# A change to a kernel

A Trainium2 kernel in raw Bass for eight cores. Each change is traced through the code before it is run; then its result is given, and at the end why.

## The inputs

From the reference program:

~~~python
kernel_name = 'mk_xattn_ffn_d4_seqx_r8_2d1d85'
~~~

The reference program's inputs, by name, type and shape, before any split over the cores:

~~~text
x: float32 [16, 64, 512]
ctx_4096: float32 [16, 64, 512]
mask_BxSxS2_ff0: float32 [16, 64, 64]
mask_1x1xSxS2_ff0: float32 [1, 1, 64, 64]
L0_xattn_Wq_w: float32 [512, 512]
L0_xattn_Wq_b: float32 [512]
L0_xattn_Wk_w: float32 [512, 512]
L0_xattn_Wk_b: float32 [512]
L0_xattn_fn_w: float32 [512]
L0_xattn_qn_w: float32 [512]
L0_xattn_kn_w: float32 [512]
L0_ffn_base_W: float32 [512, 512]
L0_ffn_gate_W: float32 [28, 512]
L0_ffn_lora_A: float32 [28, 8, 512]
L0_ffn_lora_B: float32 [28, 512, 8]
L1_xattn_wq: float32 [512, 4096]
L1_xattn_wk: float32 [512, 1024]
L1_xattn_wv: float32 [512, 1024]
L1_xattn_wo: float32 [4096, 512]
L1_ffn_weight_packed: int32 [8192, 16]
L1_ffn_weight_scale: float16 [8192, 1]
L1_ffn_weight_var_mask: bool [8192]
L1_ffn_bias: float32 [512]
L2_xattn_Wq: float32 [4096, 512]
L2_xattn_Wk: float32 [1024, 512]
L2_xattn_Wv: float32 [1024, 512]
L2_xattn_Wo: float32 [512, 4096]
L2_xattn_q_norm_w: float32 [128]
L2_xattn_k_norm_w: float32 [128]
L2_ffn_router_w: float32 [4, 512]
L2_ffn_A: float32 [4, 16, 512]
L2_ffn_B: float32 [4, 512, 16]
L3_xattn_Wq: float32 [512, 4096]
L3_xattn_Wk: float32 [512, 512]
L3_xattn_Wv: float32 [512, 512]
L3_xattn_Wo: float32 [4096, 512]
L3_ffn_W_base: float32 [512, 512]
L3_ffn_b_base: float32 [512]
L3_ffn_A_w: float32 [16, 512]
L3_ffn_B_w: float32 [512, 16]
L3_ffn_router_w: float32 [8, 512]
L3_ffn_cores: float32 [8, 16, 16]
~~~

## The kernel

This version passes the check below. Parts that the changes do not touch are left out, as marked.

~~~python
from contextlib import ExitStack
import concourse.bass as bass
import numpy as np
from concourse import mybir
F32 = mybir.dt.float32
F32R = mybir.dt.float32r
F16 = mybir.dt.float16
I32 = mybir.dt.int32
U32 = mybir.dt.uint32
U8 = mybir.dt.uint8
ALU = mybir.AluOpType
ACT = mybir.ActivationFunctionType
AX_X = mybir.AxisListType.X
P = 128
CORES = 8
B, S, D = 16, 64, 512
BPC = B // CORES
KC = D // P
HD = 128
HEADS = 32
GH = 4
GROUPS = HEADS // GH
NEG = -1.0e30
NKV = 8 * HD
C_BLK, C_COS, C_SIN, C_IOTA, C_END = 0, 128, 256, 384, 416
LAYERS = ("L1", "L2", "L3")
LAG_Q, LAG_S, LAG_P, LAG_O = 1, 2, 3, 4
STEPS = GROUPS + LAG_O
class Ffn:
    def __init__(self, name, phase, base, bias, experts, rank, mix, scale):
        self.name, self.phase, self.base, self.bias, self.experts, self.rank = name, phase, base, bias, experts, rank
        self.mix, self.scale = mix, scale
        self.wide = experts * rank
        self.chunks = 2 if self.wide > P else 1
        self.chunk = self.wide // self.chunks if self.chunks > 1 else P
        self.down = (rank if mix else self.wide) + experts
# ... lines 37 to 39 left out
F3 = Ffn("F3", 7, True, True, 8, 16, True, 2.0)
FFNS = {f.name: f for f in (F0, F1, F2, F3)}
VALUE_STEPS = (1, 2)
def layer_blocks(lay):
    out = []
    for i in range(STEPS):
        if i < GROUPS:
            out.append((lay, "q", i))
        if lay == "L3" and i == 0:
            out += [("L3", "k", "x"), ("L3", "v", "x")]
        if lay == "L2" and i in VALUE_STEPS:
            out.append(("L2", "v", VALUE_STEPS.index(i)))
        if 0 <= i - LAG_O:
            out.append((lay, "o", i - LAG_O))
    return out
STREAM = [("L0", "k"), ("L0", "q"), ("L1", "k", 0), ("L1", "k", 1), ("L1", "v", 0), ("F0", "base"), ("L1", "v", 1)] + layer_blocks("L1")
STREAM += [("L2", "k", 0), ("F1", "base"), ("L2", "k", 1)] + layer_blocks("L2")
STREAM += [("L3", "k", "ctx"), ("L3", "v", "ctx")] + layer_blocks("L3") + [("F3", "base")]
def weight_of(block):
    return block[:2] if block[0] == "L3" and block[1] != "q" and block[1] != "o" else block
WEIGHTS = list(dict.fromkeys(weight_of(b_) for b_ in STREAM if b_[0] != "F1"))
F1_BLOCK = STREAM.index(("F1", "base"))
RING, HIGH = 10, 4
ROWS_IN = 6
PLAIN_QUERIES = 4
SPLIT_OUTPUTS = {"L1": (), "L2": (4, 5, 6), "L3": (4, 5, 6, 7)}
def native(block):
    if block[1] == "q":
        return block[0] == "L0" or block[2] < PLAIN_QUERIES
    if block[1] == "o":
        return block[2] not in SPLIT_OUTPUTS[block[0]]
    return block[1] == "base" or block[2:] == ("x",) or block[0] in ("L0", "L1") or block[:2] == ("L2", "v")
SPLITTED = [b_ for b_ in STREAM if not native(b_)]
SPLIT_AT = {("L1", i_): ("L1", "q", i_ + 2) for i_ in range(PLAIN_QUERIES - 2, GROUPS - 2)}
SPLIT_AT.update({(lay_, i_): (lay_, "q", i_ + PLAIN_QUERIES) for lay_ in ("L2", "L3") for i_ in range(GROUPS - PLAIN_QUERIES)})
SPLIT_AT.update({(lay_, g_): (lay_, "o", g_) for lay_ in ("L2", "L3") for g_ in (4, 5, 6)})
SPLIT_AT.update({("L1", 8): ("L2", "k", 0), ("L1", 9): ("L2", "k", 1), ("L2", 8): ("L3", "k", "ctx"), ("L2", 9): ("L3", "v", "ctx")})
SPLIT_AT["L3", 8] = ("L3", "o", 7)
BLOCK = KC * D
DENSE = [b_ for b_ in STREAM if b_[1] in ("k", "q", "v")]
GATES = ["F0", "F2", "F3"]
for f_, before_ in (("F0", ("L1", "v", 0)), ("F2", ("L3", "k", "ctx")), ("F3", ("L3", "q", GROUPS - 1))):
    DENSE.insert(DENSE.index(before_) + 1, (f_, "gate"))
SPLIT_PHASES = [2, 4, 6]
TURNS = [("x", 0), ("L0", "k"), ("L0", "q"), ("x", 1), ("L1", "k", 0), ("x", 2), ("L1", "k", 1)]
TURNS += [("L1", "q", g_) for g_ in range(GROUPS)]
TURNS += [("x", 3), ("L2", "k", 0), ("x", 4), ("L2", "k", 1)] + [("L2", "q", g_) for g_ in range(GROUPS)]
TURNS += [("x", 5), ("L3", "k", "ctx"), ("x", 6), ("L3", "q", 0), ("L3", "k", "x")] + [("L3", "q", g_) for g_ in range(1, GROUPS)] + [("x", 7)]
NORMED = [d_ for d_ in DENSE if d_[0] == "L2" and d_[1] in "kq"]
ROWS = [t_ for t_ in TURNS if t_[0] in ("L0", "L1", "L2", "L3")]
ROTATED = [t_ for t_ in ROWS if t_[0] == "L1"]
POOL_ADDS = [("L1", "k", 1)] + [("L1", "q", g_) for g_ in range(LAG_O, GROUPS)]
GROUP_USES = {lay_: [(lay_, g_) for g_ in range(GROUPS)] for lay_ in LAYERS}
SCORES = ["L0"] + GROUP_USES["L1"] + GROUP_USES["L2"] + GROUP_USES["L3"] + ["F3"]
PTURNS = ["L0", "F0"] + GROUP_USES["L1"] + GROUP_USES["L2"] + ["F2"] + GROUP_USES["L3"] + ["F3"]
OUTS = GROUP_USES["L1"] + GROUP_USES["L2"] + GROUP_USES["L3"]
SPLIT_OUTS = [u_ for u_ in OUTS if u_[1] in SPLIT_OUTPUTS[u_[0]]]
SUMS = ["L0", "F0", "L1", "F1", "L2", "F2", "L3", "F3"]
def build(nc, a, out):
    with ExitStack() as ctx:
        def sb(name, cols, dt=F32):
            return ctx.enter_context(nc.sbuf_tensor(name, [P, cols], dt))
        def sem(name):
            return ctx.enter_context(nc.semaphore(name))
        o_banks = ctx.enter_context(nc.psum_tensor("o_banks", [P, 2 * 512], F32))
        bank = [ctx.enter_context(nc.psum_tensor(f"bank{i}", [P, 512], F32)) for i in range(6)]
        dense_bank, turn_bank, score_bank, pt_bank, sum_bank = bank[0:2], bank[2], bank[3], bank[4], bank[5]
        o_by_batch = o_banks[:, :].rearrange("p (b f) -> p b f", b=BPC)[:, :, 0:256]
        x = sb("x", D)
        xn = sb("xn", D)
        xT, cT = [[sb(f"{n}_{p}", KC * P, F32R)[:, :].rearrange("p (c r) -> p c r", c=KC) for p in ("hi", "lo")] for n in ("xT", "cT")]
        ring, low = [], []
        for i in range(RING):
            with nc.sbuf_tensor(f"w_ring{i}", [P, BLOCK], F32) as loaded_block:
                ring.append(loaded_block)
            low.append(sb(f"w_low{i}", BLOCK, F32R))
        high = [sb(f"w_high{i}", BLOCK, F32R) for i in range(HIGH)]
        l0_rows = sb("l0_rows", 2 * D)
        c_nat, feat = l0_rows[:, 0:D], l0_rows[:, D:2 * D]
        x32 = c_nat
        gate_w = sb("gate_w", KC * F0.down)
        identity, cst = sb("identity", P), sb("cst", C_END)
        bias_rows = {"F1": sb("bias_F1", D), "F3": sb("bias_F3", D)}
        row_in = bias_rows["F1"][0:ROWS_IN, :]
        cT32 = sb("cT32", KC * P)[:, :].rearrange("p (c r) -> p c r", c=KC)
        m1, m2 = sb("m1", 4 * S), sb("m2", 4 * S)
        with nc.sbuf_tensor("up_F0", [P, 2 * D], F32) as up_f0:
            up = {"F0": up_f0}
        oT_lo = [sb(f"oT_lo{i}", GH * P, F32R)[:, :].rearrange("p (h r) -> p h r", h=GH) for i in range(2)]
        up.update({"F2": sb("up_F2", D), "F3": sb("up_F3", D)})
        cores = sb("cores", P)
        rows = [sb(f"rows{i}", D) for i in range(2)]
        rope_a, rope_b = sb("rope_a", D), sb("rope_b", D)
        squares, bk_row = rope_b, rope_a[:, :]
        kT = [sb(f"kT{i}", NKV) for i in range(2)]
        v = [sb(f"v{i}", NKV) for i in range(2)]
        qT = [sb(f"qT{i}", GH * P) for i in range(2)]
        s_sb = sb("s_sb", 512)
        probs = [sb(f"probs{i}", 512) for i in range(2)]
        pT = [sb(f"pT{i}", 512) for i in range(2)]
        xT32 = probs[0][:, :].rearrange("p (c r) -> p c r", c=KC)
        oT, oT_hi = [], []
        for i in range(2):
            with nc.sbuf_tensor(f"oT{i}", [P, GH * P], F32) as whole_output:
                oT.append(whole_output[:, :].rearrange("p (h r) -> p h r", h=GH))
            oT_hi.append(sb(f"oT_hi{i}", GH * P, F32R)[:, :].rearrange("p (h r) -> p h r", h=GH))
        hm = sb("hm", 2 * P)
        mT = sb("mT", P)
        packed, scale16, mask_words = sb("packed", 2 * D, I32), sb("scale16", 2 * D, F16), sb("mask_words", D // 2, I32)
        nib, scales = up["F0"][:, :].bitcast(I32), l0_rows[:, :]
        mask8 = mask_words[:, :].bitcast(U8)
        small = sb("small", 192)
        idx8 = sb("idx8", 8, U32)
        ident = identity[:, :]
        blk = cst[:, C_BLK:C_BLK + P]
        iota = cst[:, C_IOTA:C_IOTA + 32]
        stats, mv, rstd = small[:, 0:6], small[:, 6:8], small[:, 8:9]
        mx, sm, rc = small[:, 12:16], small[:, 16:20], small[:, 20:24]
        ss, rn = small[:, 24:28], small[:, 28:32]
        feat_ss, feat_r = small[:, 32:33], small[:, 33:34]
        ss0 = {"q": small[:, 34:35], "k": small[:, 35:36]}
        r0 = {"q": small[:, 36:37], "k": small[:, 37:38]}
        eps5, eps6, eps_q = small[:, 9:10], small[:, 10:11], small[:, 11:12]
        qk_w = small[:, 48:52]
        lg, top8, idxf = small[:, 56:88], small[:, 88:96], small[:, 96:98]
        gate_d, gate_e, gate_a, gate_r = [small[:, 98 + i:99 + i] for i in range(4)]
        norm_w, tables = small[:, 162:163], small[:, 164:188]
        fn_t, _, _, qn_t, kn_t, norms = [tables.rearrange("p (c r) -> p r c", r=ROWS_IN)[:, i, :] for i in range(ROWS_IN)]
        gates, gates2 = small[:, 104:132], small[:, 132:160]
        s_x, s_ctx, s_ident, s_cst, s_rows = sem("x_loaded"), sem("ctx_loaded"), sem("ident_loaded"), sem("cst_loaded"), sem("rows_loaded")
        s_up0, s_f1, s_up, s_gate = sem("up_F0_loaded"), sem("f1_loaded"), sem("up_loaded"), sem("gate_loaded")
        s_mask, s_bias = sem("masks_loaded"), [sem("bias_F1_loaded"), sem("bias_F3_loaded")]
        s_out = sem("out_stored")
        loaded = [sem(f"loaded{i}") for i in range(RING)]
        f1_ready = sem("f1_ready")
        w_hi, w_lo = sem("w_hi"), sem("w_lo")
        dense_full, dense_free = sem("dense_full"), [sem(f"dense_free{i}") for i in range(2)]
        rows_ready, turn_full, turn_free = sem("rows_ready"), sem("turn_full"), sem("turn_free")
        ctx_turned, ctx_plain, ctx_hi, ctx_lo, feat_turned = sem("ctx_turned"), sem("ctx_plain"), sem("ctx_hi"), sem("ctx_lo"), sem("feat_turned")
        tables_full, tables_ready = sem("tables_full"), sem("tables_ready")
        rows_spread, bk_copied, k_biased = sem("rows_spread"), sem("bk_copied"), sem("l0_k_biased")
        xn_ready, x_added, sum_full = sem("xn_ready"), sem("x_added"), sem("sum_full")
        s_full, s_free, s_shift, s_exp = sem("scores_full"), sem("scores_free"), sem("scores_shifted"), sem("scores_exp")
        p_ready, pt_full, pt_ready = sem("probs_ready"), sem("pt_full"), sem("pt_ready")
        o_full, o_copied, o_lo, wo_done = sem("o_full"), sem("o_copied"), sem("o_lo"), sem("wo_done")
        squared, act_step, eps_ready = sem("squared"), sem("act_step"), sem("eps_ready")
        var_x, root_x, var_heads, root_heads, root_l0 = sem("var_x"), sem("root_x"), sem("var_heads"), sem("root_heads"), sem("root_l0")
        x_half, x_hi, x_lo, x_plain = sem("x_half_turned"), sem("x_hi"), sem("x_half_lo"), sem("x_plain")
        rotated = sem("rotated")
        feat_ready, bias_added, mx_ready = sem("feat_ready"), sem("bias_added"), sem("mixed_ready")
        gate_in, gate_out = sem("gate_in"), sem("gate_out")
        zeroed, norm_ready = sem("zeroed"), sem("norm_ready")
        dve_step = sem("dve_step")
        def nth(uses, use):
            return uses.index(use) + 1
        def slot_loads(n):
            return len([m for m in range(n + 1) if m % RING == n % RING and m != F1_BLOCK])
        def at(*block_):
            return STREAM.index(block_)
        def summed(name):
            if name in LAYERS:
                return wo_done, nth(OUTS, (name, GROUPS - 1))
            return sum_full, nth([u for u in SUMS if u not in LAYERS], name)
        def used(n):
            block_ = STREAM[n]
            if block_[1] == "o":
                return wo_done, nth(OUTS, (block_[0], block_[2]))
            if block_[1] == "base":
                return summed(block_[0])
            return dense_full, nth(DENSE, block_)
        HALVES = [slice(0, BLOCK // 2), slice(BLOCK // 2, BLOCK)]
        def high_area(n):
            return high[SPLITTED.index(STREAM[n]) % HIGH][:, :]
        def low_area(n):
            return low[n % RING][:, :]
        def by_chunk(area):
            return area.rearrange("p (c n) -> p c n", c=KC)
        def heads(ap):
            return ap.rearrange("p (h d) -> p h d", h=GH)
        def turned(ap):
            return ap.rearrange("p (c r) -> p c r", r=P)
        x_banks = (turn_bank, pt_bank)
        def l3_rows(of):
            return [(b if of == "x" else 1 - b, slice(b * S, (b + 1) * S)) for b in range(BPC)]
        def plain_x_ready(phase, j):
            return (turn_free, nth(TURNS, ("x", phase))) if j else (x_plain, phase + 1)
        spread = {"fn": o_banks[:, D:2 * D], "bk": sum_bank[:, :]}
        def split_in(lay, i):
            return [at(*SPLIT_AT[lay, i])] if (lay, i) in SPLIT_AT else []
        def last_group(lay):
            return lay, GROUPS - 1
        def phase_of(use):
            return SUMS.index(use if use in SUMS else use[0])
        def scored(use):
            return s_full, nth(SCORES, use)
        block = ctx.enter_context(nc.Block())
        @block.sync
        def _(sp):
            sp.dma_start(x[:, :], a["x"]).then_inc(s_x, 16)
            sp.dma_start(c_nat, a["ctx"]).then_inc(s_ctx, 16)
            for n, name in enumerate(STREAM):
                if name == ("L1", "k", 0):
                    sp.dma_start(cst[:, :], a["cst"]).then_inc(s_cst, 16)
# ... lines 243 to 253 left out
                if name == ("L1", "o", 2):
                    sp.dma_start(up["F2"][:, :], a["upF2"]).then_inc(s_up, 16)
                    sp.dma_start(up["F3"][:, :], a["upF3"]).then_inc(s_up, 16)
                    sp.dma_start(cores[:, :], a["cores"]).then_inc(s_up, 16)
                if name in (("L1", "q", 7), ("L3", "q", 4)):
                    f = F2 if name[0] == "L1" else F3
                    sp.wait_ge(dense_full, nth(DENSE, ((F0 if f is F2 else F2).name, "gate")))
                    sp.dma_start(gate_w[:, 0:KC * f.down], a["g" + f.name]).then_inc(s_gate, 16)
                if name == ("L1", "o", 3):
                    sp.wait_ge(rows_spread, 3)
                    sp.dma_start(bias_rows["F1"][:, :], a["biasF1"].partition_broadcast(P)).then_inc(s_bias[0], 16)
                    sp.dma_start(bias_rows["F3"][:, :], a["biasF3"].partition_broadcast(P)).then_inc(s_bias[1], 16)
                if n == F1_BLOCK:
                    continue
                if n >= RING:
                    sp.wait_ge(*used(n - RING))
                sp.dma_start(ring[n % RING][:, :], a["w"][WEIGHTS.index(weight_of(name))]).then_inc(loaded[n % RING], 16)
            sp.wait_ge(x_added, nth(SUMS, "F3"))
            sp.dma_start(out, x[:, :]).then_inc(s_out, 16)
            sp.wait_ge(s_out, 16)
        @block.gpsimd
        def _(pool):
            pool.memset(eps5, 1e-5)
            pool.memset(eps6, 1e-6)
            pool.memset(eps_q, D * 1e-6).then_inc(eps_ready, 1)
            pool.memset(hm[:, :], 0.0).then_inc(zeroed, 1)
            for use in POOL_ADDS:
                m = ROWS.index(use)
                pool.wait_ge(rotated, nth(ROTATED, use))
                pool.wait_ge(turn_full, nth(TURNS, ROWS[m - 2]))
                nc.gpsimd.tensor_tensor(rows[m % 2][:, :], rope_a[:, :], rope_b[:, :], ALU.add).then_inc(rows_ready, 1)
            for f in (F1, F3):
                pool.wait_ge(xn_ready, f.phase + 1)
                pool.wait_ge(s_bias[f is F3], 16)
                nc.gpsimd.tensor_tensor(x[:, :], x[:, :], bias_rows[f.name][:, :], ALU.add).then_inc(bias_added, 1)
        @block.scalar
        def _(act):
            def high_half(n, j):
                m = SPLITTED.index(STREAM[n])
                if j == 0:
                    act.wait_ge(loaded[n % RING], 16 * slot_loads(n))
                if j == 0 and m >= HIGH:
                    act.wait_ge(*used(STREAM.index(SPLITTED[m - HIGH])))
                half = HALVES[j]
                nc.scalar.activation(high_area(n)[:, half], ring[n % RING][:, half], ACT.Copy).then_inc(w_hi, 1)
            def high_w(n):
                high_half(n, 0)
                high_half(n, 1)
            steps = [0]
            def chain(ins):
                steps[0] += 1
                ins.then_inc(act_step, 1)
                act.wait_ge(act_step, steps[0])
            def root(dst, src, scale, eps, done):
                chain(nc.scalar.activation(dst, src, ACT.Ln, scale=scale, bias=eps))
                nc.scalar.activation(dst, dst, ACT.Exp, scale=-0.5).then_inc(done, 1)
            def norm_x(phase):
                act.wait_ge(var_x, phase + 1)
                root(rstd, mv[:, 1:2], 1.0, eps5, root_x)
            def norm_heads(use):
                act.wait_ge(var_heads, nth(NORMED, use))
                root(rn, ss, 1.0 / HD, eps5, root_heads)
            def by_half(area, j):
                return area[:, j * 2:j * 2 + 2, :]
            def x_turned(phase, j):
                if j == 0:
                    act.wait_ge(x_half, phase + 1)
                else:
                    act.wait_ge(turn_full, nth(TURNS, ("x", phase)))
                return turned(x_banks[j][:, 0:2 * P])
            def high_x(phase):
                act.wait_ge(*plain_x_ready(phase, 1))
                nc.scalar.activation(xT[0], turned(x32), ACT.Copy).then_inc(x_hi, 1)
            def plain_x(phase):
                for j in range(2):
                    src = x_turned(phase, j)
                    dst = xT32 if phase == 0 else turned(x32)
                    nc.scalar.activation(by_half(dst, j), src, ACT.Copy).then_inc(turn_free if j else x_plain, 1)
            def copy_turned(use, dst, src, scale=1.0):
                act.wait_ge(turn_full, nth(TURNS, use))
                nc.scalar.activation(dst, src, ACT.Copy, scale=scale).then_inc(turn_free, 1)
            def turned_keys(lay, j):
                use = (lay, "k", j)
                src = heads(turn_bank[:, :])
                if lay != "L3":
                    if lay == "L2":
                        act.wait_ge(norm_ready, 1)
                    copy_turned(use, heads(kT[LAYERS.index(lay)][:, j * D:(j + 1) * D]), src, norm_w if lay == "L2" else 1.0)
                    return
                act.wait_ge(*scored(last_group("L1")))
                act.wait_ge(turn_full, nth(TURNS, use))
                dst = kT[0][:, :].rearrange("p (h b k) -> p h b k", h=4, b=BPC)
                for i, (b, place) in enumerate(l3_rows(j)):
                    ins = nc.scalar.activation(dst[:, :, b, place], src[:, :, i * S:(i + 1) * S], ACT.Copy)
                ins.then_inc(turn_free, 1)
            def values(lay, j):
                use = (lay, "v", j)
                n = DENSE.index(use)
                act.wait_ge(dense_full, n + 1)
                src = dense_bank[n % 2]
                if lay == "L3":
                    act.wait_ge(o_full, nth(OUTS, last_group("L1")))
                    for b, place in l3_rows(j):
                        ins = nc.scalar.activation(v[0][place, b * D:(b + 1) * D], src[place, :], ACT.Copy)
                else:
                    ins = nc.scalar.activation(v[LAYERS.index(lay)][:, j * D:(j + 1) * D], src[:, :], ACT.Copy)
                ins.then_inc(dense_free[n % 2], 1)
            def square_heads(use):
                n = DENSE.index(use)
                act.wait_ge(dense_full, n + 1)
                act.wait_ge(rows_ready, ROWS.index(use))
                nc.scalar.activation(squares[:, :], dense_bank[n % 2][:, :], ACT.Square).then_inc(squared, 1)
            def exp_scores(use, width, scale, total=None):
                act.wait_ge(s_shift, nth(SCORES, use))
                sv = s_sb[:, 0:width]
                if total is None:
                    nc.scalar.activation(sv, sv, ACT.Exp, scale=scale).then_inc(s_exp, 1)
                else:
                    nc.scalar.activation(sv, sv, ACT.Exp, scale=scale, accum_out=total).then_inc(s_exp, 1)
            def copy_probs(use, width=512, rows_=P, scale=1.0):
                n = PTURNS.index(use)
                act.wait_ge(pt_full, n + 1)
                if n >= 2 and PTURNS[n - 2] in OUTS:
                    act.wait_ge(o_full, nth(OUTS, PTURNS[n - 2]))
                elif n >= 2:
                    act.wait_ge(*summed(PTURNS[n - 2]))
                nc.scalar.activation(pT[n % 2][0:rows_, 0:width], pt_bank[0:rows_, 0:width], ACT.Copy, scale=scale).then_inc(pt_ready, 1)
            def copy_o(use):
                n = OUTS.index(use)
                act.wait_ge(o_full, n + 1)
                if n >= 2:
                    act.wait_ge(wo_done, n - 1)
                dst = (oT_hi if use in SPLIT_OUTS else oT)[n % 2].rearrange("p h (b r) -> p b h r", b=BPC)
                nc.scalar.activation(dst, o_by_batch.rearrange("p b (h r) -> p b h r", h=GH), ACT.Copy).then_inc(o_copied, 1)
            nc.scalar.preload_act_table_set("natural_log_exp_and_others")
            act.dma_start(row_in, a["rows"]).then_inc(s_rows, 16)
# ... lines 390 to 392 left out
            act.wait_ge(tables_full, 1)
            nc.scalar.activation(tables, score_bank[:, 0:KC * ROWS_IN], ACT.Copy).then_inc(tables_ready, 1)
            act.wait_ge(ctx_turned, 1)
            nc.scalar.activation(cT32, turned(o_banks[:, 0:D]), ACT.Copy).then_inc(ctx_plain, 1)
            plain_x(0)
            nc.scalar.activation(squares[:, :], c_nat, ACT.Square, accum_out=feat_ss).then_inc(squared, 1)
            act.wait_ge(squared, 1)
            root(feat_r, feat_ss, 1.0 / D, eps6, root_l0)
            act.wait_ge(ctx_plain, 1)
            nc.scalar.activation(cT[0], cT32, ACT.Copy).then_inc(ctx_hi, 1)
            act.wait_ge(rows_spread, 2)
            nc.scalar.activation(bk_row, spread["bk"], ACT.Copy).then_inc(bk_copied, 1)
            def l0_rows_of(j):
                return rows[ROWS.index(("L0", j)) % 2][:, :]
# ... lines 407 to 411 left out
            act.wait_ge(dense_full, nth(DENSE, ("L0", "q")))
            nc.scalar.activation(l0_rows_of("q"), dense_bank[DENSE.index(("L0", "q")) % 2][:, :], ACT.Copy).then_inc(rows_ready, 1)
            act.wait_ge(rows_ready, nth(ROWS, ("L0", "q")))
            act.sem_inc(dense_free[DENSE.index(("L0", "q")) % 2], 1)
# ... lines 416 to 425 left out
            def ffn(f, between=None):
                act.wait_ge(gate_in, ("F0", "F2", "F3").index(f.name) + 1)
                if f.mix:
                    nc.scalar.activation(gates[:, 0:f.experts], gates[:, 0:f.experts], ACT.Exp, accum_out=gate_a).then_inc(gate_out, 1)
                else:
                    nc.scalar.activation(gate_e, gate_d, ACT.Exp).then_inc(gate_out, 1)
                if between:
                    between()
                copy_probs(f.name, f.chunks * P, f.chunk, 1.0 if f.mix else f.scale)
                if f.mix:
                    act.wait_ge(s_full, nth(SCORES, f.name))
                    nc.scalar.activation(mT[:, :], score_bank[:, 0:P], ACT.Copy, scale=f.scale).then_inc(mx_ready, 1)
            def copy_queries(use):
                n = OUTS.index(use)
                if n >= 2:
                    act.wait_ge(*scored(OUTS[n - 2]))
                copy_turned((use[0], "q", use[1]), qT[n % 2][:, :].rearrange("p (b h r) -> p h b r", b=BPC, h=GH),
                            turn_bank[:, :].rearrange("p (h b r) -> p h b r", h=GH, b=BPC))
# ... lines 444 to 536 left out
            norm_x(6)
            plain_x(6)
            values("L3", "ctx")
            high_x(6)
            attend("L3")
            norm_x(7)
            plain_x(7)
            ffn(F3)
        @block.vector
        def _(dve):
            steps = [0]
            def mark(ins):
                steps[0] += 1
                ins.then_inc(dve_step, 1)
                return steps[0]
            def chain(ins):
                dve.wait_ge(dve_step, mark(ins))
            def low_w(n):
                m = SPLITTED.index(STREAM[n])
                dve.wait_ge(w_hi, 2 * m + 2)
                nc.vector.tensor_tensor(low_area(n), ring[n % RING][:, :], high_area(n).bitcast(F32), ALU.subtract).then_inc(w_lo, 1)
            def low_x(phase):
                dve.wait_ge(x_hi, SPLIT_PHASES.index(phase) + 1)
                nc.vector.tensor_tensor(xT[1], turned(x32), xT[0].bitcast(F32), ALU.subtract).then_inc(x_lo, 1)
            def layer_norm(phase, between=None):
                chain(nc.vector.bn_stats(stats, x[:, :]))
                nc.vector.bn_aggr(mv, stats).then_inc(var_x, 1)
                if between:
                    between()
                dve.wait_ge(root_x, phase + 1)
                if phase >= 1:
                    dve.wait_ge(turn_full, nth(TURNS, ("x", phase - 1)))
                nc.vector.tensor_scalar(xn[:, :], x[:, :], mv[:, 0:1], rstd, ALU.subtract, ALU.mult).then_inc(xn_ready, 1)
            def add_sum(name, biases=0):
                if biases:
                    dve.wait_ge(bias_added, biases)
                dve.wait_ge(*summed(name))
                nc.vector.tensor_tensor(x[:, :], sum_bank[:, :], x[:, :], ALU.add).then_inc(x_added, 1)
                dve.wait_ge(x_added, nth(SUMS, name))
            def rows_of(use):
                n = ROWS.index(use)
                if n >= 1:
                    dve.wait_ge(rows_ready, n)
                if n >= 2:
                    dve.wait_ge(turn_full, nth(TURNS, ROWS[n - 2]))
                return rows[n % 2][:, :]
            def rope(use):
                n = DENSE.index(use)
                if use not in POOL_ADDS:
                    dst = rows_of(use)
                dve.wait_ge(rows_ready, ROWS.index(use))
# ... lines 588 to 597 left out
                if use not in POOL_ADDS:
                    nc.vector.tensor_tensor(dst, rope_a[:, :], rope_b[:, :], ALU.add).then_inc(rows_ready, 1)
            def norm_heads(use):
                n = DENSE.index(use)
                dst = rows_of(use)
                dve.wait_ge(squared, 3 + nth(NORMED, use))
                nc.vector.tensor_reduce(ss, heads(squares[:, :]), AX_X, ALU.add).then_inc(var_heads, 1)
                dve.wait_ge(root_heads, nth(NORMED, use))
                nc.vector.tensor_tensor(heads(dst), heads(dense_bank[n % 2][:, :]), rn.unsqueeze(2).to_broadcast([P, GH, HD]), ALU.mult)\
                    .then_inc(rows_ready, 1)
                dve.wait_ge(rows_ready, nth(ROWS, use))
                dve.sem_inc(dense_free[n % 2], 1)
            def copy_rows(use):
                n = DENSE.index(use)
                dst = rows_of(use)
                dve.wait_ge(dense_full, n + 1)
                nc.vector.tensor_copy(dst, dense_bank[n % 2][:, :]).then_inc(rows_ready, 1)
                dve.wait_ge(rows_ready, nth(ROWS, use))
                dve.sem_inc(dense_free[n % 2], 1)
            def take_rows(use):
                {"L1": rope, "L2": norm_heads, "L3": copy_rows}[use[0]](use)
            def gates_top2(f, bank_):
# ... lines 620 to 626 left out
                chain(nc.vector.max(top8, logits))
                nc.vector.tensor_tensor(gate_d, top8[:, 1:2], top8[:, 0:1], ALU.subtract).then_inc(gate_in, 1)
                chain(nc.vector.max_index(idx8[:, :], top8, logits))
                chain(nc.vector.tensor_copy(idxf, idx8[:, 0:2]))
# ... lines 631 to 635 left out
                mark(nc.vector.reciprocal(gate_r, gate_a))
                dve.wait_ge(dve_step, max(first, second))
                chain(nc.vector.tensor_tensor(gates[:, 0:e], gates[:, 0:e], gates2[:, 0:e], ALU.add))
                return bank_[:, 0:w].rearrange("p (e r) -> p e r", e=e)
            def gates_all(f, bank_):
                e, r = f.experts, f.rank
                chain(nc.vector.tensor_reduce(gate_d, bank_[:, r:r + e], AX_X, ALU.max))
                nc.vector.tensor_scalar(gates[:, 0:e], bank_[:, r:r + e], gate_d, None, ALU.subtract).then_inc(gate_in, 1)
                dve.wait_ge(gate_out, 3)
                chain(nc.vector.reciprocal(gate_r, gate_a))
                return bank_[:, 0:r].unsqueeze(1).to_broadcast([P, e, r])
            def middle(f):
                n = DENSE.index((f.name, "gate"))
                dve.wait_ge(dense_full, n + 1)
                dve.wait_ge(zeroed, 1)
                h = (gates_all if f.mix else gates_top2)(f, dense_bank[n % 2])
                e = f.experts
                nc.vector.scalar_tensor_tensor(out=hm[:, 0:f.wide].rearrange("p (e r) -> p e r", e=e), in0=h, scalar=gate_r,
                                               in1=gates[:, 0:e].unsqueeze(2).to_broadcast([P, e, f.rank]),
                                               op0=ALU.mult, op1=ALU.mult).then_inc(p_ready, 1)
                dve.wait_ge(p_ready, nth(PTURNS, f.name))
                dve.sem_inc(dense_free[n % 2], 1)
            def f1_nibbles(part):
                if part:
                    chain(nc.vector.tensor_scalar(packed[:, :], packed[:, :], 15, None, ALU.bitwise_and))
                else:
                    chain(nc.vector.tensor_scalar(nib, packed[:, :], 4, 15, ALU.logical_shift_right, ALU.bitwise_and))
            def f1_scales(part):
                if part:
                    chain(nc.vector.tensor_tensor(scales, scale16[:, :], scales, ALU.mult))
                else:
                    dve.wait_ge(s_f1, 3 * 16)
                    chain(nc.vector.tensor_scalar(scales, mask8, 0.5, 0.5, ALU.mult, ALU.add))
            def f1_weight(half):
                dve.wait_ge(*used(F1_BLOCK - RING))
                dst = ring[F1_BLOCK % RING][:, HALVES[half]].rearrange("p (s n) -> p s n", s=2)
                of_half = slice(half * D, (half + 1) * D)
                for part, src in enumerate((packed[:, :], nib)):
                    nc.vector.scalar_tensor_tensor(out=dst[:, part, :], in0=src[:, of_half], scalar=-8.0, in1=scales[:, of_half],
                                                   op0=ALU.add, op1=ALU.mult).then_inc(f1_ready, 1)
            dve.wait_ge(s_x, 16)
            layer_norm(0)
            dve.wait_ge(ctx_plain, 1)
            dve.wait_ge(tables_ready, 1)
            nc.vector.tensor_tensor(oT[0], cT32, fn_t.unsqueeze(2).to_broadcast([P, KC, P]), ALU.mult).then_inc(feat_turned, 1)
            nc.vector.tensor_tensor(norm_w, norms[:, 0:1], norms[:, 1:2], ALU.mult).then_inc(norm_ready, 1)
            chain(nc.vector.tensor_tensor(qk_w, qn_t, kn_t, ALU.mult))
# ... lines 683 to 686 left out
            dve.wait_ge(ctx_hi, 1)
            nc.vector.tensor_tensor(cT[1], cT32, cT[0].bitcast(F32), ALU.subtract).then_inc(ctx_lo, 1)
            use = ("L0", "k")
            k_rows = rows_of(use)
            dve.wait_ge(bk_copied, 1)
            dve.wait_ge(dense_full, nth(DENSE, use))
            nc.vector.scalar_tensor_tensor(out=k_rows, in0=dense_bank[DENSE.index(use) % 2][:, :], scalar=feat_r, in1=bk_row,
                                           op0=ALU.mult, op1=ALU.add).then_inc(k_biased, 1)
            dve.wait_ge(k_biased, 1)
            dve.sem_inc(dense_free[DENSE.index(use) % 2], 1)
# ... lines 697 to 699 left out
            nc.vector.tensor_tensor(qT[1][:, :].rearrange("p (c r) -> p c r", c=KC), turn_bank[:, :].rearrange("p (c r) -> p c r", c=KC),
                                    qk_w.unsqueeze(2).to_broadcast([P, KC, P]), ALU.mult).then_inc(turn_free, 1)
            sv = s_sb[:, 0:P]
            dve.wait_ge(s_cst, 16)
            dve.wait_ge(s_full, 1)
            dve.wait_ge(root_l0, 3)
            nc.vector.scalar_tensor_tensor(out=sv, in0=score_bank[:, 0:P], scalar=r0["q"], in1=blk,
                                           op0=ALU.mult, op1=ALU.add).then_inc(s_free, 1)
            dve.wait_ge(s_free, 1)
            chain(nc.vector.tensor_reduce(mx[:, 0:1], sv, AX_X, ALU.max))
            nc.vector.tensor_scalar(sv, sv, mx[:, 0:1], None, ALU.subtract).then_inc(s_shift, 1)
            dve.wait_ge(s_exp, 1)
            chain(nc.vector.reciprocal(rc[:, 0:1], sm[:, 0:1]))
# ... lines 713 to 717 left out
            def attend(lay):
# ... lines 719 to 721 left out
                def shift_scores(use):
                    dve.wait_ge(p_ready, PTURNS.index(use))
                    dve.wait_ge(s_full, nth(SCORES, use))
                    src = score_bank[:, 0:4 * w].rearrange("p (j k) -> p j k", j=4)
                    if not wide:
                        m = m1 if lay == "L1" else m2
                        nc.vector.scalar_tensor_tensor(out=s_sb[:, 0:4 * w], in0=score_bank[:, 0:4 * w], scalar=float(HD) ** -0.5, in1=m[:, :],
                                                       op0=ALU.mult, op1=ALU.add).then_inc(s_free, 1)
                        dve.wait_ge(s_free, nth(SCORES, use))
                        src = sv
                    chain(nc.vector.tensor_reduce(mx, src, AX_X, ALU.max))
                    nc.vector.tensor_tensor(sv, src, mx.unsqueeze(2).to_broadcast([P, 4, w]), ALU.subtract).then_inc(s_shift, 1)
                def low_o(use):
                    n = OUTS.index(use)
                    dve.wait_ge(o_copied, n + 1)
                    hi, lo = [o[n % 2].rearrange("p h (b r) -> p b h r", b=BPC) for o in (oT_hi, oT_lo)]
                    nc.vector.tensor_tensor(lo, o_by_batch.rearrange("p b (h r) -> p b h r", h=GH), hi.bitcast(F32), ALU.subtract).then_inc(o_lo, 1)
                def probabilities(use):
                    dve.wait_ge(s_exp, nth(SCORES, use))
                    chain(nc.vector.tensor_reduce(sm, sv, AX_X, ALU.add))
                    chain(nc.vector.reciprocal(rc, sm))
                    n = OUTS.index(use)
                    if n >= 2:
                        dve.wait_ge(pt_full, nth(PTURNS, OUTS[n - 2]))
                    dst = probs[n % 2][:, 0:4 * w].rearrange("p (j k) -> p j k", j=4)
                    nc.vector.tensor_tensor(dst, sv, rc.unsqueeze(2).to_broadcast([P, 4, w]), ALU.mult).then_inc(p_ready, 1)
# ... lines 748 to 820 left out
            layer_norm(5)
            take_rows(("L3", "k", "ctx"))
            middle(F2)
            add_sum("F2")
            layer_norm(6)
            attend("L3")
            add_sum("L3")
            layer_norm(7)
            middle(F3)
            add_sum("F3", 2)
        @block.tensor
        def _(pe):
            def stream(dst, n, lhs, first, last, high=None, low=None, between={}):
                whi, wlo = by_chunk(high_area(n)), by_chunk(low_area(n))
                m = SPLITTED.index(STREAM[n])
                def high_low():
                    for c in range(KC):
                        if c == 0:
                            pe.wait_ge(w_lo, m + 1)
                        yield nc.tensor.matmul(dst, lhs(c)[0], wlo[:, c, :], start=False, stop=last and not low and c == KC - 1)
                def low_high():
                    for c in range(KC):
                        if low:
                            low(c)
                        yield nc.tensor.matmul(dst, lhs(c)[1], whi[:, c, :], start=False, stop=last and bool(low) and c == KC - 1)
                for c in range(KC):
                    if c % 2 == 0:
                        pe.wait_ge(w_hi, 2 * m + c // 2 + 1)
                    if high:
                        high(c)
                    nc.tensor.matmul(dst, lhs(c)[0], whi[:, c, :], start=first and c == 0, stop=False)
                def both():
                    yield from high_low() if low else low_high()
                    yield from low_high() if low else high_low()
                for c, ins in enumerate(both()):
                    if c in between:
                        between[c]()
                return ins
            def stream_raw(dst, n, lhs, first, last, between={}, ready=None):
                w = by_chunk(ring[n % RING][:, :])
                pe.wait_ge(*((f1_ready, 4) if n == F1_BLOCK else (loaded[n % RING], 16 * slot_loads(n))))
                for c in range(KC):
                    if ready:
                        ready(c)
                    ins = nc.tensor.matmul(dst, lhs(c), w[:, c, :], start=first and c == 0, stop=last and c == KC - 1)
                    if c in between:
                        between[c]()
                return ins
            def high_of(phase):
                return lambda c: c == 0 and pe.wait_ge(x_hi, SPLIT_PHASES.index(phase) + 1)
            def low_of(phase):
                return lambda c: c == 0 and pe.wait_ge(x_lo, SPLIT_PHASES.index(phase) + 1)
            def x_rows(c):
                return [p[:, c, :] for p in xT]
            def ctx_rows(c):
                return [p[:, c, :] for p in cT]
            def plain_of(phase):
                def wait(c):
                    if c % 2 == 0:
                        pe.wait_ge(*plain_x_ready(phase, c // 2))
                return wait
            def bank_free(use):
                n = DENSE.index(use)
                if n >= 2:
                    pe.wait_ge(dense_free[n % 2], (n - 2) // 2 + 1)
                return dense_bank[n % 2][:, :]
            def dense_ctx(use, between={}):
                stream_raw(bank_free(use), at(*use), lambda c: cT32[:, c, :], True, True, between).then_inc(dense_full, 1)
            def dense_x(use, phase, between={}):
                stream_raw(bank_free(use), at(*use), lambda c: x32[:, c * P:(c + 1) * P], True, True, between, plain_of(phase)).then_inc(dense_full, 1)
            def dense(use, lhs, phase=None, between={}):
                n = DENSE.index(use)
                w = STREAM.index(use)
                bank_free(use)
                waits = (high_of(phase), low_of(phase)) if phase is not None else (None, None)
                stream(dense_bank[n % 2][:, :], w, lhs, True, True, *waits, between).then_inc(dense_full, 1)
            def gate(f):
                n = DENSE.index((f.name, "gate"))
                pe.wait_ge(s_gate, 16 * nth(GATES, f.name))
                pe.wait_ge(dense_free[n % 2], (n - 2) // 2 + 1)
                for c in range(KC):
                    plain_of(f.phase)(c)
                    ins = nc.tensor.matmul(dense_bank[n % 2][:, 0:f.down], x32[:, c * P:(c + 1) * P], gate_w[:, c * f.down:(c + 1) * f.down],
                                           start=c == 0, stop=c == KC - 1)
                ins.then_inc(dense_full, 1)
            def turn(use, src, every_second=False):
                n = TURNS.index(use)
                if n >= 1:
# ... lines 909 to 921 left out
            def turn_ctx():
                for c in range(KC):
                    ins = nc.tensor.transpose(o_banks[:, c * P:(c + 1) * P], c_nat[:, c * P:(c + 1) * P], ident)
                ins.then_inc(ctx_turned, 1)
            def spread_row(i, dst, stop=True):
                return nc.tensor.matmul(dst, ident[0:ROWS_IN, i:i + 1].to_broadcast([ROWS_IN, P]), row_in, start=True, stop=stop)
            def turn_tables():
                for c in range(KC):
                    ins = nc.tensor.transpose(score_bank[:, c * ROWS_IN:(c + 1) * ROWS_IN], row_in[:, c * P:(c + 1) * P], ident[0:ROWS_IN, 0:ROWS_IN])
                ins.then_inc(tables_full, 1)
            def turn_x(phase):
                if phase:
                    pe.wait_ge(pt_ready, max([0] + [nth(PTURNS, u) for u in PTURNS if phase_of(u) < phase]))
                pe.wait_ge(xn_ready, phase + 1)
                turn(("x", phase), xn[:, :], phase == F1.phase)
            def turn_rows(use):
                pe.wait_ge(rows_ready, nth(ROWS, use))
                turn(use, rows[ROWS.index(use) % 2][:, :])
            def base(f, last, between={}):
                return stream_raw(sum_bank[:, :], at(f.name, "base"), lambda c: x32[:, c * P:(c + 1) * P], True, last, between, plain_of(f.phase))
            def turn_middle(f):
                n = PTURNS.index(f.name)
                pe.wait_ge(p_ready, n + 1)
                pe.wait_ge(pt_ready, n)
                for c in range(f.chunks):
                    ins = nc.tensor.transpose(pt_bank[0:f.chunk, c * P:(c + 1) * P], hm[:, c * f.chunk:(c + 1) * f.chunk], ident)
                ins.then_inc(pt_full, 1)
            def mix(f):
                n = PTURNS.index(f.name)
                pe.wait_ge(s_up, 3 * 16)
                pe.wait_ge(pt_ready, n + 1)
                nc.tensor.matmul(score_bank[:, 0:P], cores[:, :], pT[n % 2][:, 0:P], start=True, stop=True).then_inc(s_full, 1)
            def experts_up(f):
                n = PTURNS.index(f.name)
                pe.wait_ge(*((s_up0, 16) if f is F0 else (s_up, 3 * 16)))
                pe.wait_ge(pt_ready, n + 1)
                if f.mix:
                    pe.wait_ge(mx_ready, 1)
                mid = mT if f.mix else pT[n % 2]
                for c in range(f.chunks):
                    ins = nc.tensor.matmul(sum_bank[:, :], mid[0:f.chunk, c * P:(c + 1) * P], up[f.name][0:f.chunk, c * D:(c + 1) * D],
                                           start=not f.base and c == 0, stop=c == f.chunks - 1)
                ins.then_inc(sum_full, 1)
            def keep_clock(times):
                for _ in range(times):
                    nc.tensor.matmul(score_bank[:, :], cT[0][:, 0, :], cT[0].rearrange("p c r -> p (c r)"), start=True, stop=True)
# ... lines 968 to 976 left out
            pe.wait_ge(feat_turned, 1)
            stream_raw(k_bank, at("L0", "k"), lambda c: oT[0][:, c, :], True, True).then_inc(dense_full, 1)
            spread_row(2, q_bank, False).then_inc(rows_spread, 1)
            stream_raw(q_bank, at("L0", "q"), lambda c: xT32[:, c, :], False, True, ready=plain_of(0)).then_inc(dense_full, 1)
            turn_rows(("L0", "k"))
            pe.wait_ge(ctx_plain, 1)
            def scores_l0():
                pe.wait_ge(turn_free, nth(TURNS, ("L0", "q")))
                for c in range(KC):
                    ins = nc.tensor.matmul(score_bank[:, 0:P], qT[0][:, c * P:(c + 1) * P], qT[1][:, c * P:(c + 1) * P],
                                           start=c == 0, stop=c == KC - 1)
                ins.then_inc(s_full, 1)
            dense_ctx(("L1", "k", 0), {0: lambda: turn_rows(("L0", "q")), 2: scores_l0})
            def turn_l0():
                pe.wait_ge(p_ready, 1)
                nc.tensor.transpose(pt_bank[:, 0:P], s_sb[:, 0:P], ident).then_inc(pt_full, 1)
            def attended_l0():
                pe.wait_ge(pt_ready, 1)
                pe.wait_ge(feat_ready, 1)
                nc.tensor.matmul(sum_bank[:, :], pT[0][:, 0:P], feat, start=True, stop=True).then_inc(sum_full, 1)
            dense_ctx(("L1", "k", 1), {1: turn_l0, 2: attended_l0})
            dense_ctx(("L1", "v", 0), {2: lambda: turn_x(1)})
# ... lines 999 to 1046 left out
                    def turn_probs(g):
                        n = PTURNS.index((lay, g))
                        slot = OUTS.index((lay, g)) % 2
                        pe.wait_ge(p_ready, n + 1)
                        pe.wait_ge(pt_ready, n)
                        for j in range(4 if wide else 2):
                            ins_ = nc.tensor.transpose(pt_bank[:, j * P:(j + 1) * P], probs[slot][:, j * P:(j + 1) * P], ident)
                        ins_.then_inc(pt_full, 1)
# ... lines 1055 to 1085 left out
                        def next_parts():
                            output(g + 1)
                            if i < GROUPS + LAG_S - 1:
                                scores(i + 1 - LAG_S)
# ... lines 1090 to 1126 left out
def kernel(**inputs):
# ... lines 1128 to 1130 left out
    def by_input(m):
        return m.reshape(KC, P, m.shape[1]).transpose(1, 0, 2).reshape(P, KC * m.shape[1])
    def pad(m, n):
        out = np.zeros((n,) + m.shape[1:], m.dtype)
        out[:m.shape[0]] = m
        return out
# ... lines 1137 to 1159 left out
    cst[:, C_COS:C_COS + HD] = np.tile(np.concatenate([np.cos(ang), np.cos(ang)], axis=1), (BPC, 1))
    cst[:, C_SIN:C_SIN + HD] = np.tile(np.concatenate([-np.sin(ang), np.sin(ang)], axis=1), (BPC, 1))
# ... lines 1162 to 1168 left out
    shared = {
# ... lines 1170 to 1176 left out
        "m2": np.tile(m2, (2, 4)),
# ... lines 1178 to 1188 left out
    for core in range(CORES):
        own = slice(core * BPC, (core + 1) * BPC)
        m1 = np.tile(f["mask_BxSxS2_ff0"][own][::-1].transpose(1, 0, 2).reshape(S, BPC * S), (2, 2))
# ... lines 1192 to 1195 left out
    aps = {k: nc.dram_tensor(f"in_{k}", v.shape, mybir.dt.from_np(v.dtype), kind="ExternalInput").ap() for k, v in maps[0].items()}
    out = nc.dram_tensor("out_x", (P, D), F32, kind="ExternalOutput").ap()
# ... lines 1198 to 1201 left out
~~~

## The check

Each version is built for the chip and then run in the instruction-level simulator with its race detector on. The run must end, and the outputs must be finite and agree with the reference within bounds. A version can fail by a data race, a semaphore race, a deadlock, NaN or inf, wrong values, a read of memory that it has not written, or a refusal by the build. The simulator fills memory that was never written with NaN and refuses most reads of bytes that still belong to an earlier tile.

## Change 1, to the kernel above

~~~diff
--- before.py
+++ after.py
@@ -70,6 +70,8 @@
         return block[2] not in SPLIT_OUTPUTS[block[0]]
     return block[1] == "base" or block[2:] == ("x",) or block[0] in ("L0", "L1") or block[:2] == ("L2", "v")
 SPLITTED = [b_ for b_ in STREAM if not native(b_)]
+ADDED = [b_ for b_ in SPLITTED if b_[0] in ("L2", "L3") and b_[1] == "q"]
+SUBTRACTED = [b_ for b_ in SPLITTED if b_ not in ADDED]
 SPLIT_AT = {("L1", i_): ("L1", "q", i_ + 2) for i_ in range(PLAIN_QUERIES - 2, GROUPS - 2)}
 SPLIT_AT.update({(lay_, i_): (lay_, "q", i_ + PLAIN_QUERIES) for lay_ in ("L2", "L3") for i_ in range(GROUPS - PLAIN_QUERIES)})
 SPLIT_AT.update({(lay_, g_): (lay_, "o", g_) for lay_ in ("L2", "L3") for g_ in (4, 5, 6)})
@@ -172,7 +174,7 @@
         s_out = sem("out_stored")
         loaded = [sem(f"loaded{i}") for i in range(RING)]
         f1_ready = sem("f1_ready")
-        w_hi, w_lo = sem("w_hi"), sem("w_lo")
+        w_hi, w_lo, w_negated, w_added = sem("w_hi"), sem("w_lo"), sem("w_negated"), [sem(f"w_added{i}") for i in range(HIGH)]
         dense_full, dense_free = sem("dense_full"), [sem(f"dense_free{i}") for i in range(2)]
         rows_ready, turn_full, turn_free = sem("rows_ready"), sem("turn_full"), sem("turn_free")
         ctx_turned, ctx_plain, ctx_hi, ctx_lo, feat_turned = sem("ctx_turned"), sem("ctx_plain"), sem("ctx_hi"), sem("ctx_lo"), sem("feat_turned")
@@ -212,6 +214,11 @@
             return high[SPLITTED.index(STREAM[n]) % HIGH][:, :]
         def low_area(n):
             return low[n % RING][:, :]
+        def low_ready(n):
+            if STREAM[n] in ADDED:
+                i = ADDED.index(STREAM[n])
+                return w_added[i % HIGH], 16 * (i // HIGH + 1)
+            return w_lo, SUBTRACTED.index(STREAM[n]) + 1
         def by_chunk(area):
             return area.rearrange("p (c n) -> p c n", c=KC)
         def heads(ap):
@@ -283,6 +290,10 @@
                 pool.wait_ge(turn_full, nth(TURNS, ROWS[m - 2]))
                 nc.gpsimd.tensor_tensor(rows[m % 2][:, :], rope_a[:, :], rope_b[:, :], ALU.add).then_inc(rows_ready, 1)
             for f in (F1, F3):
+                if f is F3:
+                    for i, block_ in enumerate(ADDED):
+                        pool.wait_ge(w_negated, 2 * i + 2)
+                        pool.dma_start(low_area(at(*block_)), a["w"][WEIGHTS.index(block_)], accum_op=ALU.add).then_inc(w_added[i % HIGH], 16)
                 pool.wait_ge(xn_ready, f.phase + 1)
                 pool.wait_ge(s_bias[f is F3], 16)
                 nc.gpsimd.tensor_tensor(x[:, :], x[:, :], bias_rows[f.name][:, :], ALU.add).then_inc(bias_added, 1)
@@ -299,6 +310,10 @@
             def high_w(n):
                 high_half(n, 0)
                 high_half(n, 1)
+                if STREAM[n] in ADDED:
+                    for j, half in enumerate(HALVES):
+                        act.wait_ge(w_hi, 2 * SPLITTED.index(STREAM[n]) + j + 1)
+                        nc.scalar.activation(low_area(n)[:, half], high_area(n)[:, half].bitcast(F32), ACT.Copy, scale=-1.0).then_inc(w_negated, 1)
             steps = [0]
             def chain(ins):
                 steps[0] += 1
@@ -552,6 +567,8 @@
             def chain(ins):
                 dve.wait_ge(dve_step, mark(ins))
             def low_w(n):
+                if STREAM[n] in ADDED:
+                    return
                 m = SPLITTED.index(STREAM[n])
                 dve.wait_ge(w_hi, 2 * m + 2)
                 nc.vector.tensor_tensor(low_area(n), ring[n % RING][:, :], high_area(n).bitcast(F32), ALU.subtract).then_inc(w_lo, 1)
@@ -836,7 +853,7 @@
                 def high_low():
                     for c in range(KC):
                         if c == 0:
-                            pe.wait_ge(w_lo, m + 1)
+                            pe.wait_ge(*low_ready(n))
                         yield nc.tensor.matmul(dst, lhs(c)[0], wlo[:, c, :], start=False, stop=last and not low and c == KC - 1)
                 def low_high():
                     for c in range(KC):
~~~

### Trace

1. Hunks in order.
 - `ADDED` and `SUBTRACTED` partition `SPLITTED`: `ADDED` holds the split `"q"` blocks of L2 and L3.
 - New semaphores: `w_negated`, and `w_added`, a list of `HIGH` = 4.
 - `low_ready(n)` gives the semaphore and value that the tensor engine waits on.
 - The Pool block gains eight accumulating DMAs into `low_area`, between the F1 and the F3 bias add.
 - `high_w` gains two ScalarE copies, high to low with scale -1.0.
 - `low_w` on the vector engine returns at once for `ADDED`.
 - `high_low` waits on `low_ready(n)` instead of `w_lo, m + 1`.

2. The lists. `native` returns `block[2] < PLAIN_QUERIES` for queries, so q4..q7 of L1, L2 and L3 are split. `SPLITTED` by index is: L1 q4..q7 = 0..3; L2 k0, k1 = 4, 5; L2 q4..q7 = 6..9; L2 o4..o6 = 10..12; L3 k ctx, v ctx = 13, 14; L3 q4..q7 = 15..18; L3 o4..o7 = 19..22. `ADDED` has 8 members, m = 6..9 and 15..18. `SUBTRACTED` has 15. Both keep stream order.

3. Which bytes is `low`? `with nc.sbuf_tensor(f"w_ring{i}", ...)` closes before `low.append(sb(f"w_low{i}", ...))`, so `w_low{i}` takes the freed bytes of `w_ring{i}`. The old subtraction was in place: loaded minus high, over loaded. Does the new negation destroy data still needed? It overwrites the loaded block with -high, and the DMA then adds the weight again from DRAM: -high + w = w - high. The reload uses `a["w"][WEIGHTS.index(block_)]`; `weight_of` leaves L2 and L3 query blocks unchanged, so this is the same row that SP loaded. The arithmetic closes.

4. Is the ring read before it is overwritten? For m = 6, `high_half(n, 0)` and `high_half(n, 1)` increment `w_hi` to 13 and 14. The first negation waits for 2*6+0+1 = 13, the second for 14. Each wait covers the completed read of that ring half and the completed write of that high half. For m = 18 the values are 37 and 38, matching. ScalarE alone increments `w_hi`, in its program order. The negation adds nothing to `w_hi`, so the PE's `2 * m + c // 2 + 1` still counts correctly. The line `act.wait_ge(w_hi, ...)` orders the alias.

5. Is the vector engine another reader of those bytes? `low_w` formerly read ring and high and wrote low; for `ADDED` it returns before its wait and its instruction. No vector access of the block remains in the printed lines. The dropped wait `dve.wait_ge(w_hi, 2 * m + 2)` guarded only the dropped subtraction.

6. Pool's order. `w_negated` rises by two per `ADDED` block. For i = 0 Pool waits for 2, for i = 3 for 8, for i = 7 for 16; the total is 16. Both halves have then completed, so the accumulating DMA reads a fully written destination. The Trainium skill warns that an accumulate reads its destination and writes it later with nothing holding the bytes between. The candidates for interference are the SP load of the slot, ScalarE and the PE. ScalarE has finished with the block's low area; the PE touches low only after `w_added`; SP reloads only after `used`, treated in step 8.

7. Is sharing `w_added[i % HIGH]` a semaphore race? i = 0 (L2 q4) and i = 4 (L3 q4) share index 0, with wait values 16 and 32. The skill says that two DMAs in flight on one semaphore can fill each other's count. DMA 4 waits for `w_negated` 10, which follows `high_half` of m = 15. That one waits for `used` of m = 11, L2 o5, signalled by the PE through `wo_done`. The output projection of group 5 follows the q4 product on the PE, whose `high_low` waited for 16 on `w_added[0]`. The pair i = 3 and 7: m = 18 waits for `used` of m = 14, L3 v ctx, after L2 q7. So at most one DMA per semaphore is in flight, and each wait sees full multiples of 16.

8. Reuse of areas. The high slot of m = 6 is next taken by m = 10, after `used` of m = 6, which is `dense_full` of L2 q4. The negation that reads it is earlier on ScalarE and completed before the DMA, which precedes `w_added`, PE and `dense_full`. The ring slot: SP waits for `used(n - RING)` before reloading. `dense_full` is incremented by the last matmul, after the PE's `w_added` wait, so the accumulate has landed.

9. `w_lo` counts. With eight blocks no longer incrementing it, its total is 15. L2 o4 waits for 6+1 = 7: before it L1 q4..q7 and L2 k0, k1 give 6, and its own gives 7. L3 k ctx waits for 10, L3 o4 for 12, L3 o7 for 15. The unchanged `m + 1` would have hung, but `low_ready` replaces it. No other wait on `w_lo` is printed.

10. Deadlock? Pool's DMAs come after the F1 add, which needs `xn_ready` 4 if F1 has phase 3 (its position in `SUMS`); L2's queries belong to phase 4, so Pool is free in time. The F3 add needs `xn_ready` 8, after the L3 attention, so waiting first for the L3 query blocks is no cycle. ScalarE does not wait for Pool; PE waits for Pool, and Pool for ScalarE. ScalarE for m = 10 waits for the L2 q4 product, whose DMA needs only `w_negated` 2, already given. The order in which `attend` issues the splits, and whether it uses `high_w` or calls `high_half` directly, is left out. A direct `high_half` on an `ADDED` block would skip the negation and hang, but nothing printed shows this.

11. Legality. ScalarE reads SBUF and writes SBUF. The DMA is issued from Pool: the skill ties both accumulate and cast to the software descriptor path and says a float32r destination always casts, so the F32 source and F32R destination are on the only engine allowed. The shape is [128, 2048] on both sides, one contiguous 8 KiB run per partition, with few descriptors. No new SBUF is allocated, and five semaphores are added.

12. Values. -high is a float32r value already, so the negated copy is exact. If w is added in fp32 and the sum rounded to float32r, low is what the subtraction gave. If w were rounded to float32r before the addition, low would be near zero and eight projections would lose precision. The Trainium skill does not say in which order a casting accumulate rounds, nor whether the build accepts the two together. This stays a risk, not a finding.

13. Weighing. The riskiest access is the accumulating DMA into bytes shared with the ring. `pool.wait_ge(w_negated, 2 * i + 2)` orders it after its seed, and `pe.wait_ge(*low_ready(n))` orders its consumer and, through `dense_full`, the reload. Counts, semaphores and aliases hold. What remains is the rounding order of the casting accumulate and the hidden call sites of `high_w`. The forecast is that the version should pass, with wrong values or a build refusal at the DMA as the main alternatives.

Verdict before the run: it passes the check (chance of passing: 66 in 100).

### Result

The version passed the check. It also gave the right result on a Trainium2 chip.

## Why change 1 passed

A near version read memory that it had not written, or went out of bounds:

~~~text
RuntimeError: Attempt to read data for sbuf tensor w_low2 (id: 17) accessed memory that's potentially conflicting with
  - w_ring2 (line 115, 
~~~

From that version to this one (the hunks that bear on the fault; 4 others are left out):

~~~diff
--- before.py
+++ after.py
@@ -178,5 +175,5 @@
         loaded = [sem(f"loaded{i}") for i in range(RING)]
         f1_ready = sem("f1_ready")
-        w_hi, w_lo, w_added = sem("w_hi"), sem("w_lo"), [sem(f"w_added{i}") for i in range(HIGH)]
+        w_hi, w_lo, w_negated, w_added = sem("w_hi"), sem("w_lo"), sem("w_negated"), [sem(f"w_added{i}") for i in range(HIGH)]
         dense_full, dense_free = sem("dense_full"), [sem(f"dense_free{i}") for i in range(2)]
         rows_ready, turn_full, turn_free = sem("rows_ready"), sem("turn_full"), sem("turn_free")
@@ -296,6 +293,6 @@
                 if f is F3:
                     for i, block_ in enumerate(ADDED):
-                        pool.wait_ge(w_hi, 2 * SPLITTED.index(block_) + 2)
-                        pool.dma_start(low_area(at(*block_)), high_area(at(*block_)), accum_op=ALU.add).then_inc(w_added[i % HIGH], 16)
+                        pool.wait_ge(w_negated, 2 * i + 2)
+                        pool.dma_start(low_area(at(*block_)), a["w"][WEIGHTS.index(block_)], accum_op=ALU.add).then_inc(w_added[i % HIGH], 16)
                 pool.wait_ge(xn_ready, f.phase + 1)
                 pool.wait_ge(s_bias[f is F3], 16)
@@ -310,8 +307,12 @@
                     act.wait_ge(*used(STREAM.index(SPLITTED[m - HIGH])))
                 half = HALVES[j]
-                nc.scalar.activation(high_area(n)[:, half], ring[n % RING][:, half], ACT.Copy, scale=-1.0 if STREAM[n] in ADDED else 1.0).then_inc(w_hi, 1)
+                nc.scalar.activation(high_area(n)[:, half], ring[n % RING][:, half], ACT.Copy).then_inc(w_hi, 1)
             def high_w(n):
                 high_half(n, 0)
                 high_half(n, 1)
+                if STREAM[n] in ADDED:
+                    for j, half in enumerate(HALVES):
+                        act.wait_ge(w_hi, 2 * SPLITTED.index(STREAM[n]) + j + 1)
+                        nc.scalar.activation(low_area(n)[:, half], high_area(n)[:, half].bitcast(F32), ACT.Copy, scale=-1.0).then_inc(w_negated, 1)
             steps = [0]
             def chain(ins):
~~~

The easiest place to break is the destination of the accumulating DMA. An `accum_op=ALU.add` DMA reads what it adds to, and `low_area` is `w_low{i}`, laid over the freed bytes of `w_ring{i}`. The check refuses most reads of bytes that still belong to an earlier tile; that rule comes from the check's text and the message, not from a skill page.

Here ScalarE first writes both halves under the low name, `nc.scalar.activation(low_area(n)[:, half], ..., scale=-1.0).then_inc(w_negated, 1)`, and `pool.wait_ge(w_negated, 2 * i + 2)` holds the DMA until both are complete. The weight is then added again from `a["w"]`.

The near version had no such write. Its DMA added `high_area` into `low_area` after waiting only on `w_hi`, so the destination was still the loaded `w_ring2`. The message names `w_low2` against `w_ring2` but no instruction; likely it is the DMA of `("L2", "q", 4)`, stream index 32, slot 32 % 10 = 2, the first block to use that slot as low. The older subtraction avoided this by reading `ring` and writing `low_area`. On a chip the near version was not run.

The trace in hindsight. The forecast was right. Step 6 decided it: `w_negated` 2, 8 and 16 put both seed halves before the accumulate, and step 3 had found the shared bytes. Neither step names the ownership rule that the near version met. One sentence of step 10 is false as written: ScalarE does wait for Pool, since `square_heads` waits on `rows_ready`, which Pool's adds increment, and `high_half` waits through `used` for products that follow Pool's DMAs. Those waits look only to earlier Pool work, so the verdict does not change. The lists of 8 and 15 blocks, the `w_hi` values 13, 14, 37 and 38 and the `w_lo` values 7, 10, 12 and 15 recount the same. Step 7's order of the L2 projections and step 10's freedom from deadlock rest partly on left-out lines of `attend`. The result settles step 10's doubt about `high_w` and step 12's doubts about the build and precision: the casting accumulate is accepted, and its values pass in the simulator and on the chip.

To carry over. When an in-place subtraction becomes an accumulating DMA into a buffer aliased over a loaded one, check that something writes the whole destination under its own name before the DMA, and that the DMA waits for that write.
